# A change to a kernel

A Trainium2 kernel in raw Bass. Each change is traced through the code before it is run; then its result is given, and at the end why.

## The inputs

From the reference program:

~~~python
kernel_name = 'mk_decoder_postln_d1_seqx_r8_5469e0'
~~~

The reference program's inputs, by name, type and shape:

~~~text
x: float32 [16, 64, 512]
ctx_4096: float32 [16, 64, 512]
L0_attn_Wq: float32 [512, 512]
L0_attn_Wk: float32 [512, 128]
L0_attn_Wv: float32 [512, 128]
L0_attn_Wo: float32 [512, 512]
L0_xattn_Wq: float32 [512, 64]
L0_xattn_Wkv: float32 [1024, 64]
L0_xattn_Wout: float32 [64, 512]
L0_xattn_b_out: float32 [64]
L0_xattn_g: float32 [1, 64, 1]
L0_ffn_gate_w: float32 [16, 512]
L0_ffn_bias: float32 [16]
L0_ffn_Wg: float32 [16, 256, 512]
L0_ffn_Wu: float32 [16, 256, 512]
L0_ffn_Wd: float32 [16, 512, 256]
L0_ffn_Sg: float32 [256, 512]
L0_ffn_Su: float32 [256, 512]
L0_ffn_Sd: float32 [512, 256]
~~~

## The kernel

This version passes the check below. Parts that the changes do not touch are left out, as marked.

~~~python
from contextlib import ExitStack
import concourse.bass as bass
import concourse.mybir as mybir
import numpy as np
F32, F16, BF16, U32 = mybir.dt.float32, mybir.dt.float16, mybir.dt.bfloat16, mybir.dt.uint32
ALU = mybir.AluOpType
ACT = mybir.ActivationFunctionType
AX = mybir.AxisListType
B, S, H = 16, 64, 512
PAIRS = B // 2
HC = H // 128
NHQ, NHKV, D = 32, 8, 16
REP = NHQ // NHKV
NKV = NHKV * D
XH, XD = 8, 64
E, TOPK, I = 16, 4, 256
# ... lines 17 to 28 left out
def due(count):
    return not isinstance(count, int) or count > 0
def decoder_layer(nc, d):
    ctx = ExitStack()
    with ctx:
        def sb(name, shape, dt=F32):
            return ctx.enter_context(nc.sbuf_tensor(name, shape, dt))
        pairs_stack = ExitStack()
        def sb_pairs(name, shape, dt=F32):
            return pairs_stack.enter_context(nc.sbuf_tensor(name, shape, dt))
        def sem(name):
            return ctx.enter_context(nc.semaphore(name))
# ... lines 41 to 48 left out
        before = sb("before", [128, E, E])
# ... lines 50 to 61 left out
        xwq_h = sb_pairs("xwq_h", [128, H], F16)
        xwq_l = sb_pairs("xwq_l", [128, H], F16)
        xwk_h = sb_pairs("xwk_h", [128, H], F16)
        xwk_l = sb_pairs("xwk_l", [128, H], F16)
        wv_in = sb_pairs("wv_in", [XD, XH, XD])
        wout_in = sb_pairs("wout_in", [XD, XH, XD])
        pbd = sb_pairs("pbd", [128, XH, 2, XD])
        pmean = sb_pairs("pmean", [128, XH])
        xvec = sb_pairs("xvec", [128, 2 + XD])
# ... lines 71 to 98 left out
        xs = sb_pairs("xs", [128, 2, H], F16)
# ... lines 100 to 105 left out
        m_t = sb_pairs("m_t", [128, 4, 2, XD])
        qmx = sb_pairs("qmx", [128, 8, XH])
        qsum = sb_pairs("qsum", [128, 8, XH])
        qrec = sb_pairs("qrec", [128, 8, XH])
        q_e = sb_pairs("q_e", [128, 2, H])
# ... lines 111 to 131 left out
        pk = ctx.enter_context(nc.psum_tensor("pk", [128, 1024], F32))
        px = ctx.enter_context(nc.psum_tensor("px", [128, 1024], F32))
        pgu = pk[:].rearrange("p (i c) -> p i c", i=2)
        py = px[:].rearrange("p (i c) -> p i c", i=2)
# ... lines 136 to 145 left out
        s_kmm, s_kmax, s_kexp, s_ktr, s_kts = (sem(n) for n in ("s_kmm", "s_kmax", "s_kexp", "s_ktr", "s_kts"))
        s_kx, s_kxs, s_m, s_krec, s_mts = (sem(n) for n in ("s_kx", "s_kxs", "s_m", "s_krec", "s_mts"))
        s_qmm, s_qmax, s_qsub, s_qexp, s_qsum, s_qrec = (sem(n) for n in ("s_qmm", "s_qmax", "s_qsub", "s_qexp", "s_qsum", "s_qrec"))
        s_qnorm, s_qtr, s_xq = (sem(n) for n in ("s_qnorm", "s_qtr", "s_xq"))
# ... lines 150 to 179 left out
        def q_runs(j, u, lag, own, prev):
            return own if u - 2 - lag >= 0 else prev
        def k_tile(j, u):
            return (j + 1, u - 1) if u >= 1 else (j, 7)
        def k_runs(u, attend, own):
            return attend if u >= 1 else own
# ... lines 186 to 190 left out
        with nc.Block() as block:
# ... lines 192 to 247 left out
            def _(pe):
# ... lines 249 to 292 left out
                    if b == 0:
                        pe.wait_ge(s_bias, j + 1)
                    else:
                        pe.wait_ge(s_aexp, 2 * j + 1)
                    for g in range(4):
                        pe.matmul(pa[:, 256 * g:256 * g + 256], pick_g[:, g, :], bias_t[:, 256 * b:256 * b + 256],
                                  start=(g % 2 == 0), stop=False)
                    for i in range(2):
                        for half in range(2):
                            g, rows = 2 * half + i, slice(64 * half, 64 * half + 64)
                            mm = pe.matmul(pa[:, 256 * g:256 * g + 256], kbd[rows, b, 2 * i:2 * i + 2].rearrange("p i m -> p (i m)"),
                                           q_t[rows, b].rearrange("p r q -> p (r q)"), start=False, stop=(i == 1))
                    mm.then_inc(s_sct, 1)
                def weigh_values(j, b):
                    lo = 1024 - 1024 * b
                    pe.wait_ge(s_aexp, 2 * j + b + 1)
                    for gp in range(4):
                        pe.matmul(pa[32 * gp:32 * gp + 32, lo:lo + 256],
                                  vbd[:, b, gp].rearrange("p g d -> p (g d)"), prob_t[:, b, gp, :], start=True, stop=True)
                    for gp in range(4):
                        mm = pe.matmul(pa[32 * gp:32 * gp + 32, lo + 256:lo + 512], ones_gd[:], prob_t[:, b, gp, :],
                                       start=True, stop=True)
                    mm.then_inc(s_pv, 1)
                def out_proj(j):
                    pe.wait_ge(s_ot, j + 1)
                    for r in range(REP):
                        mm = pe.matmul(pa[:, 1024:1536], o_t[:, r].rearrange("p b q -> p (b q)"), wo[:, r, :],
                                       start=(r == 0), stop=(r == REP - 1))
                    mm.then_inc(s_wo, 1)
                def setup():
                    pe.wait_ge(s_wraw, 16 * len(RAW))
                    for h in range(XH):
                        for b in range(2):
                            mm = pe.matmul(pf[64 * b:64 * b + 64, 64 * h:64 * h + 64], wv_in[:, h, :], wout_in[:, h, :],
                                           start=True, stop=True)
                    mm.then_inc(s_setp, 1)
                def start():
                    pe.wait_ge(s_wl, 2)
                    qkv(0)
                    setup()
                    pe.wait_ge(s_const, 16 * len(CONSTS))
                    pe.wait_ge(s_setv, SETM)
                    pe.wait_ge(s_seta, SETA)
                    pe.wait_ge(s_setg, SETG)
                def k_product(j, u):
                    b, dt = u // 4, u % 4
                    if dt == 0:
                        pe.wait_ge(s_cl, 2 * j + b + 1)
                    if due(8 * j + u):
                        pe.wait_ge(s_kexp, 8 * j + u)
                    pe.matmul(pk[:, 0:512], xwk_h[:, 128 * dt:128 * dt + 128], cs[:, b, :], start=True, stop=False)
                    pe.matmul(pk[:, 0:512], xwk_l[:, 128 * dt:128 * dt + 128], cs[:, b, :], start=False,
                              stop=True).then_inc(s_kmm, 1)
                def k_turn(j, u):
                    pe.wait_ge(s_kexp, 8 * j + u + 1)
                    if due(8 * j + u):
                        pe.wait_ge(s_kts, 8 * j + u)
                    for t in range(4):
                        mm = pe.transpose(pk[:, 512 + 128 * t:640 + 128 * t], k_e[:, u % 2, 128 * t:128 * t + 128], ident[:])
                    mm.then_inc(s_ktr, 1)
                def k_contract(j):
                    pe.wait_ge(s_kts, 8 * j + 8)
                    pe.wait_ge(s_ld_ct, 16 * (j + 1))
                    if due(j):
                        pe.wait_ge(s_mts, j)
                    else:
                        pe.wait_ge(s_setv, SETV)
                    if due(j - 1):
                        pe.wait_ge(s_score, j - 1)
                    for t in range(4):
                        for b in range(2):
                            mm = pe.matmul(pf[64 * b:64 * b + 64, :], ctxt_st[:, t, 64 * b:64 * b + 64], k_t[:, b, t, :],
                                           start=(t == 0), stop=(t == 3))
                    mm.then_inc(s_kx, 1)
                def k_matrix(j):
                    pe.wait_ge(s_kxs, j + 1)
                    if due(j):
                        pe.wait_ge(s_vln, j)
                    for h in range(XH):
                        p = 64 * (h % 2)
# ... lines 373 to 386 stand in the diff
                    if due(8 * j + u):
                        pe.wait_ge(s_xq, 8 * j + u)
                    for t in range(4):
                        mm = pe.transpose(px[:, 512 + 128 * t:640 + 128 * t], q_e[:, u % 2, 128 * t:128 * t + 128], ident[:])
                    mm.then_inc(s_qtr, 1)
                def final(j, own):
                    pe.wait_ge(s_mts, j + 1)
                    if own:
                        pe.wait_ge(s_kxs, j + 2)
                    elif due(j):
                        pe.wait_ge(s_score, j)
                    pe.wait_ge(s_xq, 8 * j + 8)
                    for t in range(4):
                        for b in range(2):
                            mm = pe.matmul(pf[64 * b:64 * b + 64, :], m_t[:, t, b, :], x_q[:, b, t, :],
                                           start=(t == 0), stop=(t == 3))
                    mm.then_inc(s_fin, 1)
                def variance(j):
                    pe.wait_ge(s_osq, j + 1)
                    pe.matmul(pf[:], onesbd[:], osq[:], start=True, stop=True).then_inc(s_var, 1)
                def turn_x2(j, own):
                    pe.wait_ge(s_ln2, 4 * j + 4)
                    if own:
                        pe.wait_ge(s_mts, j + 2)
                    pe.wait_ge(s_vln, j + 1)
                    for c in range(HC):
                        mm = pe.transpose(pf[:, 128 * c:128 * c + 128], x2_st[:, 128 * c:128 * c + 128], ident[:])
                    mm.then_inc(s_x2t, 1)
                def gate(j):
                    pe.wait_ge(s_xfl, j + 1)
                    pe.wait_ge(s_xfh, j + 1)
                    parts = [(xf_h, gw_h), (xf_h, gw_l), (xf_l, gw_h), (xf_l, gw_l)]
                    for i, (x, w) in enumerate(parts):
                        for c in range(HC):
                            mm = pe.matmul(pf[:, 0:E], x[:, bass.ds(j, 1), c, :].rearrange("p o t -> p (o t)"), w[:, c, :],
                                           start=(i == 0 and c == 0), stop=(i == 3 and c == HC - 1))
                    mm.then_inc(s_gate, 1)
                def iteration(j, attend, own, prev, older):
                    for u in range(8):
                        qj, qu = q_tile(j, u, 0)
                        tj, tu = q_tile(j, u, 2)
                        au = a_unit(j, u)
                        if q_runs(j, u, 2, own, prev):
                            q_turn(tj, tu)
                        if attend:
                            k_product(j + 1, u)
                        if k_runs(u, attend, own):
                            k_turn(*k_tile(j, u))
                        if attend and au == 6:
# ... lines 436 to 442 stand in the diff
                            k_contract(j)
                        if own and u == 6:
                            k_matrix(j)
                        if prev and u == 7:
                            turn_x2(j - 1, own)
                        if prev and u == 5:
                            variance(j - 1)
                        if prev and u == 4:
                            final(j - 1, own)
                        if attend:
                            if u == 0 and follows(j):
                                qkv(j + 1)
                            if au == 1:
                                turn_qk(j + 1)
                            if au in (2, 3):
                                scores(j + 1, au - 2)
                            if au in (4, 5):
                                scores_t(j + 1, au - 4)
                            if au == 7:
                                out_proj(j + 1)
                        if older and u == 0:
                            gate(j - 2)
                walk(pe, start, iteration)
            @block.scalar
            def _(act):
                def split_x(j):
                    act.wait_ge(s_ld_xt, 16 * (j + 1))
                    if due(j):
                        act.wait_ge(s_qkv, j)
                    act.activation(xt_h[:], xt_st[:], ACT.Copy).then_inc(s_xh, 1)
                def values(j):
                    act.wait_ge(s_rope, 4 * j + 3)
                    if due(j):
                        act.wait_ge(s_pv, j)
                    for b in range(2):
                        for g in range(2):
                            act.activation(vbd[64 * g:64 * g + 64, b, :, g, :],
                                           pa[64 * b:64 * b + 64, 640:768].rearrange("p (a g d) -> p a g d", a=4, g=2)[:, :, g, :],
                                           ACT.Copy, scale=1 / WS).then_inc(s_vbd, 1)
                def q_out(j):
                    act.wait_ge(s_qkt, j + 1)
                    if due(2 * j):
                        act.wait_ge(s_sct, 2 * j)
                    act.activation(q_t[:].rearrange("p b r q -> p r b q"),
                                   pa[:, 1024:1536].rearrange("p (r b q) -> p r b q", r=REP, b=2), ACT.Copy).then_inc(s_qts, 1)
                def shift_out(j):
                    act.wait_ge(s_sht, j + 1)
                    act.activation(bias_t[64:128, :], pa[64:128, 1024:1536], ACT.Copy).then_inc(s_bias, 1)
                def a_exp(j, b):
                    act.wait_ge(s_sct, 2 * j + b + 1)
                    if due(2 * j - 1 + b):
                        act.wait_ge(s_pv, 2 * j - 1 + b)
                    act.activation(prob_t[:, b].rearrange("p g c -> p (g c)"), pa[:, 0:1024],
                                   ACT.Exp, scale=D ** -0.5).then_inc(s_aexp, 1)
                def a_total(j):
                    act.wait_ge(s_pv, 2 * j + 2)
                    if due(j):
                        act.wait_ge(s_ot, j)
                    act.activation(arec[:].rearrange("p (b c) -> p b c", b=2), BACK[:, :, 256:512], ACT.Ln).then_inc(s_aln, 1)
                    act.wait_ge(s_aln, j + 1)
                    act.activation(arec[:], arec[:], ACT.Exp, scale=-1.0).then_inc(s_arec, 1)
                def root1(j):
                    act.wait_ge(s_ln1, 4 * j + 3)
                    act.activation(ln1[:], mv1[:, 1:2], ACT.Ln, bias=eps[:]).then_inc(s_rs1, 1)
                    act.wait_ge(s_rs1, 2 * j + 1)
                    act.activation(rstd1[:], ln1[:], ACT.Exp, scale=-0.5).then_inc(s_rs1, 1)
                def split_c(j, b):
                    act.wait_ge(s_ld_c, 16 * (j + 1))
                    if due(8 * j - 4 + 4 * b):
                        act.wait_ge(s_kmm, 8 * j - 4 + 4 * b)
                    act.activation(cs[64 * b:64 * b + 64, b, :], ctx_st[64 * b:64 * b + 64, :], ACT.Copy).then_inc(s_ch, 1)
                def split_x1(j, b):
                    act.wait_ge(s_ln1, 4 * j + 4)
                    if due(8 * j - 4 + 4 * b):
                        act.wait_ge(s_qmm, 8 * j - 4 + 4 * b)
                    act.activation(xs[64 * b:64 * b + 64, b, :],
                                   xres[64 * b:64 * b + 64, bass.ds(j, 1), :].rearrange("p o h -> p (o h)"),
                                   ACT.Copy).then_inc(s_x1h, 1)
                def k_exp(j, u):
                    b, dt = u // 4, u % 4
# ... lines 523 to 528 left out
                    act.activation(k_e[:, u % 2, :], pk[:, 0:512], ACT.Exp, bias=kmx[:, u:u + 1], scale=-1.0,
                                   accum_out=ksum[:, dt, b:b + 1]).then_inc(s_kexp, 1)
                def k_out(j, u):
# ... lines 532 to 536 left out
                    act.activation(k_t[:, b, :, 128 * dt:128 * dt + 128],
                                   pk[:, 512:1024].rearrange("p (t c) -> p t c", t=4), ACT.Copy).then_inc(s_kts, 1)
# ... lines 539 to 543 left out
                def q_exp(j, u):
                    act.wait_ge(s_qsub, 8 * j + u + 1)
                    act.activation(q_e[:, u % 2, :], q_e[:, u % 2, :], ACT.Exp, scale=1 / WS).then_inc(s_qexp, 1)
                def q_tout(j, u):
                    b, nt = u // 4, u % 4
# ... lines 549 to 552 left out
                    act.activation(x_q[:, b, :, 128 * nt:128 * nt + 128],
                                   px[:, 512:1024].rearrange("p (t c) -> p t c", t=4), ACT.Copy).then_inc(s_xq, 1)
# ... lines 555 to 578 left out
                def setup():
                    act.wait_ge(s_wraw, 16 * len(RAW))
                    act.activation(xwq_h[:], xw_in[:, 0, :], ACT.Copy, scale=WS).then_inc(s_seta, 1)
# ... lines 582 to 588 left out
                def iteration(j, attend, own, prev, older):
                    for u in range(8):
                        qj, qu = q_tile(j, u, 0)
                        tj, tu = q_tile(j, u, 2)
# ... lines 593 to 595 left out
                        if attend and au == 1:
                            values(j + 1)
                        if own and u == 1:
                            split_x1(j, 0)
                        if attend and au == 2:
                            q_out(j + 1)
                        if attend and au == 4:
# ... lines 603 to 605 left out
                        if q_runs(j, u, 2, own, prev):
                            q_tout(tj, tu)
                        if k_runs(u, attend, own):
                            k_out(*k_tile(j, u))
                        if prev:
# ... lines 611 to 614 left out
                        if own and u == 0:
                            root1(j)
                        if attend:
                            k_exp(j + 1, u)
                        if q_runs(j, u, 0, own, prev):
                            q_exp(qj, qu)
                        if attend == 2 and u == x_unit(j):
# ... lines 622 to 624 left out
                        if attend and u == 0:
                            split_c(j + 1, 1)
                        if own:
                            if u == 2:
                                split_x1(j, 1)
                            if u == 1:
                                kx_out(j)
                        if prev and u == 4:
                            if not due(j - 1):
                                act.wait_ge(s_setv, SETV)
                            centre(j - 1)
                        if attend:
                            if au in (4, 5):
                                a_exp(j + 1, au - 4)
                            if au == 6:
                                a_total(j + 1)
                        if attend == 2 and u == 6:
                            split_c(j + 2, 0)
                act.preload_act_table_set("natural_log_exp_and_others")
                act.wait_ge(s_wqkv, 16)
                for c in range(0, HC, 2):
                    act.activation(wqkv_h[:, c:c + 2, :], w_in[:, c:c + 2, :], ACT.Copy, scale=WS).then_inc(s_wh, 1)
                walk(act, start, iteration)
            @block.vector
            def _(dve):
                def rotate(j):
                    dve.wait_ge(s_qkv, j + 1)
                    if due(j):
                        dve.wait_ge(s_qkt, j)
                    qk = pa[:, 0:H + NKV].rearrange("p (a b c) -> p a b c", b=2, c=8)
                    n = NHQ + NHKV
                    dve.tensor_tensor(qk_cos[:].rearrange("p a b c -> p a (b c)"), qk.rearrange("p a b c -> p a (b c)"),
                                      rope[:, 0, :].unsqueeze(1).to_broadcast([128, n, 16]), ALU.mult).then_inc(s_rope, 1)
                    for half in range(2):
                        dve.tensor_tensor(qk_sin[:, :, half, :], qk[:, :, 1 - half, :],
                                          rope[:, 1, 8 * half:8 * half + 8].unsqueeze(1).to_broadcast([128, n, 8]),
                                          ALU.mult).then_inc(s_rope, 1)
                    dve.wait_ge(s_rope, 4 * j + 3)
                    dve.tensor_tensor(qk_cos[:], qk_cos[:], qk_sin[:], ALU.add).then_inc(s_rope, 1)
                def key_blocks(j):
                    dve.wait_ge(s_qkt, j + 1)
                    if due(2 * j):
                        dve.wait_ge(s_sct, 2 * j)
                    dve.tensor_tensor(kbd[:],
                                      pa[:, 768:896].rearrange("p (b m) -> p b m", b=2).unsqueeze(2).to_broadcast([128, 2, 4, S]),
                                      kmask[:].unsqueeze(1).unsqueeze(3).to_broadcast([128, 2, 4, S]), ALU.mult).then_inc(s_kbd, 1)
                def a_max(j, b):
                    dve.wait_ge(s_sc, 2 * j + b + 1)
                    if b == 0:
                        if due(2 * j):
                            dve.wait_ge(s_shift, 2 * j)
                    dve.tensor_reduce(amax[:, b, :], pa[:, 0:1024].rearrange("p (g m) -> p g m", m=S), AX.X, ALU.max).then_inc(s_amax, 1)
                def a_shift(j):
                    hi = shift[:, :, 64:72, :].rearrange("p b c r -> p b (c r)")
                    lo = shift[:, :, 96:104, :].rearrange("p b c r -> p b (c r)")
                    dve.wait_ge(s_amax, 2 * j + 2)
                    if due(j):
                        dve.wait_ge(s_sht, j)
                    dve.tensor_scalar(hi, amax[:], -1.0, None, ALU.mult).then_inc(s_shift, 1)
                    dve.wait_ge(s_shift, 2 * j + 1)
                    dve.scalar_tensor_tensor(lo, amax[:], -1.0, hi, ALU.mult, ALU.subtract).then_inc(s_shift, 1)
                def o_norm(j):
                    dve.wait_ge(s_arec, j + 1)
                    if due(j):
                        dve.wait_ge(s_wo, j)
                    dve.tensor_tensor(o_t[:].rearrange("p r b q -> p b r q"),
                                      BACK[:, :, 0:256].rearrange("p b (r q) -> p b r q", r=REP),
                                      arec[:].rearrange("p (b r q) -> p b r q", r=REP, b=2), ALU.mult).then_inc(s_ot, 1)
                def norm1_stats(j):
                    dve.wait_ge(s_wo, j + 1)
                    dve.wait_ge(s_ld_x, 16 * (j + 1))
                    dve.tensor_tensor(y1[:], pa[:, 1024:1536], x_st[:], ALU.add).then_inc(s_ln1, 1)
                    dve.wait_ge(s_ln1, 4 * j + 1)
                    dve.bn_stats(st1[:], y1[:]).then_inc(s_ln1, 1)
                    dve.wait_ge(s_ln1, 4 * j + 2)
                    dve.memset(pause[:], 0.0)
                    dve.bn_aggr(mv1[:], st1[:]).then_inc(s_ln1, 1)
                def norm1(j):
                    dve.wait_ge(s_rs1, 2 * j + 2)
                    dve.tensor_scalar(xres[:, bass.ds(j, 1), :].rearrange("p o h -> p (o h)"), y1[:], mv1[:, 0:1], rstd1[:],
                                      ALU.subtract, ALU.mult).then_inc(s_ln1, 1)
                def k_max(j, u):
                    dve.wait_ge(s_kmm, 8 * j + u + 1)
# ... lines 708 to 721 stand in the diff
                    dve.tensor_reduce(qsum[:, u, :], q_e[:, u % 2, :].rearrange("p (h d) -> p h d", d=XD), AX.X,
                                      ALU.add).then_inc(s_qsum, 1)
                    dve.wait_ge(s_qsum, 8 * j + u + 1)
                    if due(8 * j - 7 + u):
                        dve.wait_ge(s_qnorm, 8 * j - 7 + u)
                    dve.reciprocal(qrec[:, u, :], qsum[:, u, :]).then_inc(s_qrec, 1)
                def k_sums(j):
                    dve.wait_ge(s_kexp, 8 * j + 8)
                    if due(j):
                        dve.wait_ge(s_mts, j)
                    dve.reciprocal(krec[:], ksum[:]).then_inc(s_krec, 1)
                def m_out(j):
                    dve.wait_ge(s_m, j + 1)
                    dve.wait_ge(s_krec, j + 1)
                    if due(j):
                        dve.wait_ge(s_fin, j)
                    dve.scalar_tensor_tensor(m_t[:].rearrange("p t b o -> p (t b) o"),
                                             pf[:].rearrange("p (g o) -> p g o", o=XD), XD ** -0.5,
                                             krec[:].rearrange("p t b -> p (t b)").unsqueeze(2).to_broadcast([128, 8, XD]),
                                             ALU.mult, ALU.mult).then_inc(s_mts, 1)
                def norm2_stats(j):
                    dve.wait_ge(s_rst, j + 1)
                    dve.scalar_tensor_tensor(y2[:], oc[:], xvec[:, 1:2], ort[:], ALU.mult, ALU.mult).then_inc(s_ln2, 1)
                    dve.wait_ge(s_ln2, 4 * j + 1)
                    dve.tensor_tensor(y2[:], y2[:], xres[:, bass.ds(j, 1), :].rearrange("p o h -> p (o h)"),
                                      ALU.add).then_inc(s_y2, 1)
                    dve.wait_ge(s_y2, j + 1)
                    dve.bn_stats(st2[:], y2[:]).then_inc(s_ln2, 1)
                    dve.wait_ge(s_ln2, 4 * j + 2)
                    dve.memset(pause[:], 0.0)
                    dve.bn_aggr(mv2[:], st2[:]).then_inc(s_ln2, 1)
                def norm2(j):
                    dve.wait_ge(s_rs2, 2 * j + 2)
                    if due(j):
                        dve.wait_ge(s_x2st, j)
                    dve.tensor_scalar(x2_st[:], y2[:], mv2[:, 0:1], rstd2[:], ALU.subtract, ALU.mult).then_inc(s_ln2, 1)
                def x2t_lo(j):
                    dve.wait_ge(s_xfh, j + 1)
                    dve.tensor_tensor(xf_l[:, bass.ds(j, 1)].rearrange("p o c t -> p (o c t)"), pf[:],
                                      xf_h[:, bass.ds(j, 1)].rearrange("p o c t -> p (o c t)"), ALU.subtract).then_inc(s_xfl, 1)
                def setup():
                    dve.wait_ge(s_const, 16 * len(CONSTS))
                    dve.tensor_copy(mask_q[:], mask_q_in).then_inc(s_setv, 1)
                    dve.tensor_copy(mask_k[:], mask_k_in).then_inc(s_setv, 1)
                    dve.wait_ge(s_wraw, 16 * len(RAW))
                    dve.tensor_reduce(bmean[:], xvec[:, 2:2 + XD], AX.X, ALU.add).then_inc(s_setv, 1)
                    dve.wait_ge(s_seta, SETA)
                    for raw, hi, lo in ((xw_in[:, 0, :], xwq_h[:], xwq_l[:]), (gw_in[:], gw_h[:], gw_l[:])):
                        dve.scalar_tensor_tensor(lo, raw, WS, hi, ALU.mult, ALU.subtract).then_inc(s_setv, 1)
                    dve.scalar_tensor_tensor(xwk_l[:], xw_in[:, 1, :], -1.0, xwk_h[:], ALU.mult, ALU.subtract).then_inc(s_setv, 1)
                def setup_values():
                    dve.wait_ge(s_setp, 1)
                    dve.tensor_reduce(pmean[:], pf[:].rearrange("p (h o) -> p h o", o=XD), AX.X, ALU.add).then_inc(s_setv, 1)
                    dve.scalar_tensor_tensor(bc[:], bmean[:], -1 / XD, xvec[:, 0:1], ALU.mult, ALU.add).then_inc(s_setv, 1)
                    dve.wait_ge(s_setv, 12)
                    dve.tensor_scalar(pmean[:], pmean[:], 1 / XD, None, ALU.mult).then_inc(s_setv, 1)
                    dve.wait_ge(s_setv, 14)
                    for b in range(2):
                        rows = slice(64 * b, 64 * b + 64)
                        dve.tensor_tensor(pbd[rows, :, b, :], pf[rows, :].rearrange("p (h o) -> p h o", o=XD),
                                          pmean[rows, :].unsqueeze(2).to_broadcast([64, XH, XD]), ALU.subtract).then_inc(s_setv, 1)
                def start():
                    setup()
                    rotate(0)
                    setup_values()
                    dve.wait_ge(s_setv, SETM)
                def iteration(j, attend, own, prev, older):
                    for u in range(8):
                        qj, qu = q_tile(j, u, 0)
                        tj, tu = q_tile(j, u, 1)
# ... lines 792 to 798 stand in the diff
                        if own and u == 0:
                            k_sums(j)
# ... lines 801 to 807 stand in the diff
                            norm2(j - 1)
                        if own and u == 0:
                            norm1(j)
                        if attend:
                            if u == 0 and follows(j):
                                rotate(j + 1)
                            if au == 1:
                                key_blocks(j + 1)
                            if au in (2, 3):
                                a_max(j + 1, au - 2)
                            if au == 3:
                                a_shift(j + 1)
                            if au == 7:
                                norm1_stats(j + 1)
                        if prev and u == 5:
                            norm2_stats(j - 1)
                dve.memset(vbd[:], 0.0).then_inc(s_setv, 1)
                dve.memset(zero[:], 0.0).then_inc(s_setv, 1)
                dve.memset(pbd[:], 0.0).then_inc(s_setv, 1)
                dve.memset(eps[:], EPS).then_inc(s_setv, 1)
                dve.memset(shift[:], 0.0).then_inc(s_setv, 1)
                for c in range(0, HC, 2):
                    dve.wait_ge(s_wh, c // 2 + 1)
                    dve.scalar_tensor_tensor(wqkv_l[:, c:c + 2, :], w_in[:, c:c + 2, :], WS, wqkv_h[:, c:c + 2, :],
                                             ALU.mult, ALU.subtract).then_inc(s_wl, 1)
                walk(dve, start, iteration)
            @block.gpsimd
            def _(pool):
                def setup():
                    pool.wait_ge(s_const, 16 * len(CONSTS))
                    pool.tensor_copy(identb[:], ident[:]).then_inc(s_setg, 1)
                    pool.tensor_copy(pick_g[:], pick_in).then_inc(s_setg, 1)
                    pool.tensor_copy(bias_t[0:64, :], bias_in[0:64, :]).then_inc(s_setg, 1)
                def q_norm(j, u):
                    pool.wait_ge(s_qrec, 8 * j + u + 1)
                    q = q_e[:, u % 2, :].rearrange("p (h d) -> p h d", d=XD)
                    pool.tensor_tensor(q, q, qrec[:, u, :].unsqueeze(2).to_broadcast([128, XH, XD]),
                                       ALU.mult).then_inc(s_qnorm, 1)
                def keep_x2(j):
                    pool.wait_ge(s_ln2, 4 * j + 4)
                    pool.wait_ge(s_x2t, j + 1)
                    pool.tensor_copy(xres[:, bass.ds(j, 1), :].rearrange("p o h -> p (o h)"), x2_st[:]).then_inc(s_x2st, 1)
                def split_x(j):
                    pool.wait_ge(s_ld_xt, 16 * (j + 1))
                    pool.wait_ge(s_xh, j + 1)
                    if due(j):
                        pool.wait_ge(s_qkv, j)
                    pool.tensor_tensor(xt_l[:], xt_st[:], xt_h[:], ALU.subtract).then_inc(s_xl, 1)
                def split_c(j, b):
                    pool.wait_ge(s_ch, 2 * j + b + 1)
                    if due(8 * j - 4 + 4 * b):
                        pool.wait_ge(s_kmm, 8 * j - 4 + 4 * b)
                    pool.tensor_tensor(cs[64 - 64 * b:128 - 64 * b, b, :], ctx_st[64 * b:64 * b + 64, :],
                                       cs[64 * b:64 * b + 64, b, :], ALU.subtract).then_inc(s_cl, 1)
                def split_x1(j, b):
                    pool.wait_ge(s_x1h, 2 * j + b + 1)
                    if due(8 * j - 4 + 4 * b):
                        pool.wait_ge(s_qmm, 8 * j - 4 + 4 * b)
                    pool.tensor_tensor(xs[64 - 64 * b:128 - 64 * b, b, :],
                                       xres[64 * b:64 * b + 64, bass.ds(j, 1), :].rearrange("p o h -> p (o h)"),
                                       xs[64 * b:64 * b + 64, b, :], ALU.subtract).then_inc(s_x1l, 1)
                def start():
                    split_x(0)
                    setup()
                    pool.wait_ge(s_setg, SETG)
                    split_c(0, 0)
                    pool.wait_ge(s_cl, 1)
                def iteration(j, attend, own, prev, older):
                    for u in range(8):
                        tj, tu = q_tile(j, u, 1)
                        if attend and u == 1:
                            pool.wait_ge(s_cl, 2 * j + 4)
                        if own and u in (2, 3):
                            pool.wait_ge(s_x1l, 2 * j + u - 1)
                        if attend == 2 and u == 7:
                            pool.wait_ge(s_cl, 2 * j + 5)
                        if q_runs(j, u, 1, own, prev):
                            q_norm(tj, tu)
                        if own or attend:
                            if u < 3:
                                if due(8 * j + u - 2):
                                    pool.wait_ge(s_qnorm, 8 * j + u - 2)
                        if attend and u == 0:
# ... lines 891 to 893 left out
                        if own and u in (1, 2):
                            split_x1(j, u - 1)
                        if attend == 2:
# ... lines 897 to 953 left out
        earlier = sb("earlier", [128, E, E])
# ... lines 955 to 984 left out
        GU = [pk[:, 0:512], pk[:, 512:1024], px[:, 0:512], px[:, 512:1024]]
        gate_t = pk[:].rearrange("p (i c) -> p i c", i=2)[:, :, 0:BLOCK]
        up_t = px[:].rearrange("p (i c) -> p i c", i=2)[:, :, 0:BLOCK]
# ... lines 988 to 990 left out
        with nc.Block() as block:
# ... lines 992 to 1260 left out
            def _(dve):
# ... lines 1262 to 1268 left out
                def route(part):
# ... lines 1270 to 1288 left out
                    if part == 1:
                        step(dve.tensor_reduce(total[:], top[:, :, 0:TOPK], AX.X, ALU.add))
# ... lines 1291 to 1299 left out
                        step(dve.tensor_reduce(begin[:], earlier[:], AX.X, ALU.add))
                        step(dve.tensor_tensor(end[:], begin[:], blocks[:], ALU.add))
                        step(dve.tensor_scalar(by_pair[:], count[:, 0:BLOCKS // 2], 2.0, end[:, E - 1:E], ALU.mult, ALU.is_lt))
                        step(dve.tensor_reduce(pairs_f[:], by_pair[:], AX.X, ALU.add))
# ... lines 1304 to 1307 left out
                        step(dve.tensor_reduce(row_f[:], owner[:], AX.X, ALU.add))
# ... lines 1309 to 1311 left out
                    if part == 2:
# ... lines 1313 to 1315 left out
                        step(dve.tensor_reduce(slot[:], pick[:], AX.X, ALU.add))
# ... lines 1317 to 1465 left out
def layouts(i):
# ... lines 1467 to 1474 left out
    b, g = i["L0_xattn_b_out"], i["L0_xattn_g"].reshape(XD)
# ... lines 1476 to 1495 left out
    return {
# ... lines 1497 to 1505 left out
        "wv": c(xwkv[H:].reshape(XH, XD, XD).transpose(1, 0, 2)),
        "wout": c(i["L0_xattn_Wout"].T.reshape(XH, XD, XD).transpose(1, 0, 2)),
        "xvec": c(np.concatenate([dup(b[:, None]), dup(g[:, None]), np.broadcast_to(b, (128, XD))], 1)),
# ... lines 1509 to 1527 left out
~~~

## The check

Each version is built for the chip and then run in the instruction-level simulator with its race detector on. The run must end, and the outputs must be finite and agree with the reference within bounds. A version can fail by a data race, a semaphore race, a deadlock, NaN or inf, wrong values, a read of memory that it has not written, or a refusal by the build. The simulator fills memory that was never written with NaN and refuses most reads of bytes that still belong to an earlier tile.

## Change 1, to the kernel above

~~~diff
--- before.py
+++ after.py
@@ -373,14 +373,19 @@
                         mm = pe.matmul(pf[p:p + 64, 128 * (h // 2):128 * (h // 2) + 128], kx[:, 64 * h:64 * h + 64],
                                        pbd[:, h].rearrange("p b o -> p (b o)"), start=True, stop=True)
                     mm.then_inc(s_m, 1)
-                def q_product(j, u):
+                def q_product(j, u, two):
                     b, nt = u // 4, u % 4
+                    out = (pk if two and u % 2 else px)[:, 0:512]
                     if nt == 0:
                         pe.wait_ge(s_x1l, 2 * j + b + 1)
-                    if due(8 * j + u):
+                    if two:
+                        pe.wait_ge(s_qsub, 8 * j + u - 1)
+                    elif due(8 * j + u):
                         pe.wait_ge(s_qsub, 8 * j + u)
-                    pe.matmul(px[:, 0:512], xs[:, b, 128 * nt:128 * nt + 128], xwq_h[:], start=True, stop=False)
-                    pe.matmul(px[:, 0:512], xs[:, b, 128 * nt:128 * nt + 128], xwq_l[:], start=False,
+                    if two and (j, u) == (PAIRS - 2, 7):
+                        pe.wait_ge(s_kexp, 8 * PAIRS)
+                    pe.matmul(out, xs[:, b, 128 * nt:128 * nt + 128], xwq_h[:], start=True, stop=False)
+                    pe.matmul(out, xs[:, b, 128 * nt:128 * nt + 128], xwq_l[:], start=False,
                               stop=True).then_inc(s_qmm, 1)
                 def q_turn(j, u):
                     pe.wait_ge(s_qnorm, 8 * j + u + 1)
@@ -436,7 +441,7 @@
                             weigh_values(j + 1, 0)
                             weigh_values(j + 1, 1)
                         if q_runs(j, u, 0, own, prev):
-                            q_product(qj, qu)
+                            q_product(qj, qu, not attend)
                         if attend and au == 4:
                             turn_shift(j + 1)
                         if own and u == 1:
@@ -708,14 +713,16 @@
                     if due(8 * j - 7 + u):
                         dve.wait_ge(s_kexp, 8 * j - 7 + u)
                     dve.tensor_reduce(kmx[:, u:u + 1], pk[:, 0:512], AX.X, ALU.min).then_inc(s_kmax, 1)
-                def q_max(j, u):
-                    q = px[:, 0:512].rearrange("p (h d) -> p h d", d=XD)
+                def q_source(u, two):
+                    return (pk if two and u % 2 else px)[:, 0:512].rearrange("p (h d) -> p h d", d=XD)
+                def q_max(j, u, two):
                     dve.wait_ge(s_qmm, 8 * j + u + 1)
-                    dve.tensor_reduce(qmx[:, u, :], q, AX.X, ALU.max).then_inc(s_qmax, 1)
+                    dve.tensor_reduce(qmx[:, u, :], q_source(u, two), AX.X, ALU.max).then_inc(s_qmax, 1)
+                def q_less(j, u, two):
                     dve.wait_ge(s_qmax, 8 * j + u + 1)
                     if due(8 * j + u - 1):
                         dve.wait_ge(s_qtr, 8 * j + u - 1)
-                    dve.tensor_tensor(q_e[:, u % 2, :].rearrange("p (h d) -> p h d", d=XD), q,
+                    dve.tensor_tensor(q_e[:, u % 2, :].rearrange("p (h d) -> p h d", d=XD), q_source(u, two),
                                       qmx[:, u, :].unsqueeze(2).to_broadcast([128, XH, XD]), ALU.subtract).then_inc(s_qsub, 1)
                 def q_total(j, u):
                     dve.wait_ge(s_qexp, 8 * j + u + 1)
@@ -792,7 +799,7 @@
                         au = a_unit(j, u)
                         if older and u == 0:
                             x2t_lo(j - 2)
-                        if q_runs(j, u, 1, own, prev):
+                        if attend and q_runs(j, u, 1, own, prev):
                             q_total(tj, tu)
                         if attend and au == 7:
                             o_norm(j + 1)
@@ -801,7 +808,11 @@
                         if attend:
                             k_max(j + 1, u)
                         if q_runs(j, u, 0, own, prev):
-                            q_max(qj, qu)
+                            q_max(qj, qu, not attend)
+                        if not attend and q_runs(j, u, 1, own, prev):
+                            q_total(tj, tu)
+                        if q_runs(j, u, 0, own, prev):
+                            q_less(qj, qu, not attend)
                         if own and u == 6:
                             m_out(j)
                         if prev and u == 6:
~~~

### Trace

1. The hunks in order.
 - PE `q_product` gains `two`. Output is `pk[:, 0:512]` for odd u when `two`, `px[:, 0:512]` otherwise. The wait on `s_qsub` drops from 8j+u to 8j+u-1 when `two`. One tile, (PAIRS-2, 7), also waits `s_kexp`.
 - The PE call passes `not attend`.
 - DVE `q_max` is split into `q_max` (reduce, `s_qmax`) and `q_less` (subtract, `s_qsub`), both reading through `q_source`.
 - DVE `q_total` stays early when `attend`.
 - Otherwise `q_total` runs between `q_max` and `q_less`.

2. Which tiles are `two`. `q_runs` gives `own if u - 2 - lag >= 0 else prev`, so with lag 0 units 2..7 of iteration j carry tiles (j,0)..(j,5), and units 0 and 1 carry (j-1,6) and (j-1,7). `q_tile` itself is left out, but `own`/`prev` force this, and the guard `(j, u) == (PAIRS - 2, 7)` agrees. PAIRS = 8, and attention works on j+1, so iteration 6 is the last with `attend`. In iteration 7 the tiles are (6,6), (6,7), (7,0)..(7,5); in iteration 8, (7,6) and (7,7). With n = 8j+u, the `two` tiles are n = 54..63. The last tile without `two` is n = 53, which is (6,5), in iteration 6 at u = 7.

3. Steady case among the `two` tiles. Tile n = 56, (7,0), writes px. Its wait is `s_qsub >= 55`, so 55 subtracts are done, tiles 0..54. Tile 54 was the last px user, tile 55 sits in pk. Tile 57 writes pk after `s_qsub >= 56`, tile 55 done. Tile 63, (7,7), waits 62, tile 61 done. The two-bank alternation holds from n = 56 on.

4. First pk tile: n = 55, (6,7). Old contents of `pk[:, 0:512]` are the key product (7,7), read by `k_max` and then `k_exp`. The wait `pe.wait_ge(s_kexp, 8 * PAIRS)` needs 64, which is `k_exp(7,7)`, and `k_exp` reads the same bank after the maximum it uses as bias. No later `k_product` runs, since it needs `attend`. `k_turn` uses columns 512..1023, another 2 KiB bank. This closes.

5. First `two` tile: n = 54, (6,6). u is even, so it writes `px[:, 0:512]`. Its wait is `s_qsub >= 8*6+6-1 = 53`, so tiles 0..52 are subtracted. Tile 53 is (6,5), and it ran with `two` false, so `out` was px despite its odd u. Its readers are `q_max(6,5)` and `q_less(6,5)` on DVE; the latter brings `s_qsub` to 54. The old wait for n = 54 was exactly 54. The question is whether any other wait puts `q_less(6,5)` before the matmul of (6,6).

6. PE waits between the product (6,5) and the product (6,6).
 - Iteration 6, u = 7, after the product: `turn_x2(5, own)` waits `s_ln2 >= 24`, `s_mts >= 7` and `s_vln >= 6`. On DVE, `norm2(5)` and `m_out(6)` run at u = 6, before `q_max(6,5)`.
 - `out_proj(7)` waits `s_ot >= 8`; `o_norm(7)` is printed ahead of `k_max` and `q_max` in its unit.
 - Iteration 7, u = 0: `q_turn(6,4)` waits `s_qnorm >= 53`, tile 52. Pool gets it from `s_qrec` 53, made by `q_total(6,4)`, which in iteration 6 at u = 7 still runs ahead of `q_max(6,5)`, because `attend` holds there. Its `s_xq >= 52` is older still.
 - `k_turn(7,7)` waits `s_kexp >= 64` and `s_kts >= 63`. `k_exp(7,7)` uses `kmx` from `k_max(7,7)`, which DVE issues just before `q_max(6,5)`. Some waits in `k_exp` and `k_out` are left out; the data those two use does not depend on `q_less(6,5)`.
 - `nt` is 2 for (6,6), so `s_x1l` is not waited.
 None of these orders the subtract.

7. Does timing or queue order rescue it? Different engines are ordered only by semaphores, as the Trainium skill's architecture page states. After `k_max(7,7)`, DVE has the reduce and the subtract over 512 columns left, while ACT runs one 512-column exp and PE four transposes. The matmul of (6,6) can begin while `q_less(6,5)` or even `q_max(6,5)` still reads the bank. The Trainium skill's PSUM page makes a TensorE write and a VectorE read in one bank and quadrant a collision. How `walk` moves between iterations is left out; no printed line sets a barrier there.

8. Remaining places. In iteration 7, DVE runs `q_max(n)`, `q_total(n-1)`, `q_less(n)`. `q_max(54)` needs `s_qmm` 55; that product needs `s_qsub` 53 and the turn of tile 52, both supplied before. `q_total(53)` needs `s_qexp` 54, from `q_exp(6,5)`, which needs only `s_qsub` 54 from the earlier `q_less`. No cycle arises.

9. Buffers of `q_less`: `q_e[:, u % 2]` is rewritten after `s_qtr >= n-1`, meaning tile n-2 is turned, and PE issues that turn ahead of product n. `qmx[:, u, :]` is read after `s_qmax >= n+1`, so the read after the same-engine write is waited. In iteration 8 at u = 2, `q_total(7,7)` still runs under `prev`, so none is dropped. PSUM reads through `q_source` use a single PSUM tensor, legal for VectorE.

10. Weighing: the alternation is sound except at its entry. Product (6,6) reuses px one subtract too early, with only the count 53 behind it, and no printed wait covers `q_less(6,5)`. The race detector is expected to report PE writing px against DVE reading it, before any wrong value would be compared.

Verdict before the run: it fails with a data race (chance of passing: 8 in 100).

### Result

The version failed with a data race.

~~~text
PsumBankConflict: PSUM bank conflict (core 0): PE WRITE(px) and the earlier DVE READ(px) both use PSUM bank 6, partitions 0-31, and nothing orders them: the earlier instruction is DVE instruction #466 and engine PE is only synchronized with DVE instructions through #464.
Prior Instruction I-3395 : DVE TensorTensor wait:S[s_qtr]>=52 out=[dt.float32@q_e_set+512:[[1024, 128], [1, 512]]] in=[dt.float32@px_set:[[1024, 128], [1, 512]], dt.float32@qmx_set+40:[[64, 128], [1, 8], [0, 64]]] op=AluOpType.subtract  update:S[s_qsub]++1
Current Instruction I-1598 :  PE Matmult wait:S[s_qsub]>=53 out=[dt.float32@px_set:[[1024, 128], [1, 512]]] in=[dt.float16@xwq_h_set:[[512, 128], [1, 512]], dt.float16@xs_set+768:[[1024, 128], [1, 128]]] start_tensor_calc=True stop_tensor_calc=False tile_size=(128, 128) tile_position=(0, 0) 
~~~

## Trying a fix

Step 5 found it, and step 6 found no cover. The PE matmul with `s_qsub>=53` and `xs_set+768` is tile (6,6). The DVE subtract with `s_qtr>=52` and `qmx_set+40` is (6,5). Both use `px`, so that product needs count 54.

~~~diff
--- before.py
+++ after.py
@@ -379,5 +379,5 @@
                     if nt == 0:
                         pe.wait_ge(s_x1l, 2 * j + b + 1)
-                    if two:
+                    if two and (j, u) != (PAIRS - 2, 6):
                         pe.wait_ge(s_qsub, 8 * j + u - 1)
                     elif due(8 * j + u):
~~~

Tile (6,6) now falls to the `elif` and waits for `s_qsub` 54, the count the kernel used before the change. `q_less(6,5)` precedes `q_max(6,6)` on DVE and needs only turns already issued, so no cycle arises. Tile (6,7) enters `pk` behind `s_kexp` 64, and from (7,0) on the shortened wait covers the tile two back. What remains is a second fault in left-out waits or in the moved `q_total`. Chance of passing: 90 in 100.

The patched version passed the check.

The pass confirms that (6,6) waiting for 54 clears the reported conflict, and that the `pk` entry at (6,7) and the moved `q_total` hold in the simulator; the patched version was not run on a chip. It cures the fault. It gives up only the overlap of product (6,6) with `q_max(6,5)` and `q_less(6,5)`, which one shared bank never allowed; `two` stays in force for the other tiles. The printed code shows no second place to mend.

## Why change 1 failed

A product may start once the last reader of its own bank is counted. The shortened wait counts up to the tile two back, which is enough by itself only if the previous tile went to the other bank. At the entry the previous tile was still produced under `attend`.

Before the change every product after the first waited for `8 * j + u`, so the preceding subtract was always done. The rule comes from the message and from the PSUM page of the Trainium skill: TensorE writing and VectorE reading one bank and quadrant together is a collision. A chip is open to the same overlap, with error 1004 and wrong reads; not run.

The trace in hindsight. The forecast before the first run was right. Steps 5 and 6 decided it and hold. The message adds that PE was synchronized with DVE only through #464, short of subtract #466, so step 7's doubt about `walk` is settled for this pair: nothing there orders it. Step 2 inferred `q_tile` from `q_runs` and the guard; the message's offsets agree. The pass of the patched version bears out, in the simulator, step 4's `pk` entry and step 8's absence of a cycle.

To carry over. When a change widens one buffer to two partway through a run, recount the wait of the first trip after the switch: its predecessor may still sit in the buffer it is about to write.
